# A change to a kernel

A Trainium2 kernel in raw Bass. Each change is traced through the code before it is run; then its result is given, and at the end why.

## The inputs

From the reference program:

~~~python
kernel_name = 'mk_conv_attn_hybrid_d4_conv_nhwc256_r4_5ef033'
~~~

The reference program's inputs, by name, type and shape:

~~~text
x: float32 [2, 16, 16, 64]
L0_conv_W_lk: float32 [64, 64]
L0_conv_W_rk: float32 [64, 64]
L0_conv_W_lv: float32 [64, 64]
L0_conv_W_rv: float32 [64, 64]
L0_conv_W_out: float32 [64, 64]
L0_conv_ln_agg_g: float32 [64]
L0_conv_ln_agg_b: float32 [64]
L0_conv_W1: float32 [64, 128]
L0_conv_b1: float32 [128]
L0_conv_W2: float32 [128, 64]
L0_conv_b2: float32 [64]
L0_conv_ln2_g: float32 [64]
L0_conv_ln2_b: float32 [64]
L1_conv_Wq: float32 [64, 64]
L1_conv_q_bias: float32 [64]
L1_conv_Wk: float32 [64, 64]
L1_conv_Wv: float32 [64, 64]
L1_conv_v_bias: float32 [64]
L1_conv_Wo: float32 [64, 64]
L1_conv_bo: float32 [64]
L2_attn_Wq: float32 [64, 512]
L2_attn_Wk: float32 [64, 512]
L2_attn_Wv: float32 [64, 512]
L2_attn_Wu: float32 [512, 64]
L2_attn_bu: float32 [64]
L2_ffn_Wr: float32 [64, 8]
L2_ffn_br: float32 [8]
L2_ffn_ln_g: float32 [8, 64]
L2_ffn_ln_b: float32 [8, 64]
L2_ffn_W1: float32 [8, 64, 256]
L2_ffn_b1: float32 [8, 256]
L2_ffn_W2: float32 [8, 256, 64]
L2_ffn_b2: float32 [8, 64]
L3_attn_norm_w: float32 [6, 64]
L3_attn_in_proj_w: float32 [6, 64, 256]
L3_attn_conv_w: float32 [6, 128, 4]
L3_attn_conv_b: float32 [6, 128]
L3_attn_x_proj_w: float32 [6, 128, 48]
L3_attn_dt_proj_w: float32 [6, 16, 128]
L3_attn_dt_proj_b: float32 [6, 128]
L3_attn_A_log: float32 [6, 128, 16]
L3_attn_D: float32 [6, 128]
L3_attn_out_proj_w: float32 [6, 128, 64]
L3_attn_norm_f_w: float32 [64]
L3_ffn_Wr: float32 [64, 8]
L3_ffn_br: float32 [8]
L3_ffn_W1: float32 [8, 64, 128]
L3_ffn_b1: float32 [8, 128]
L3_ffn_W2: float32 [8, 128, 64]
L3_ffn_b2: float32 [8, 64]
L3_ffn_gamma: float32 [64]
L3_ffn_beta: float32 [64]
~~~

## The kernel

This version passes the check below. Parts that the changes do not touch are left out, as marked.

~~~python
import math
from contextlib import ExitStack
import numpy as np
import concourse.bass as bass
from concourse import mybir
F32 = mybir.dt.float32
BF16 = mybir.dt.bfloat16
ALU = mybir.AluOpType
ACT = mybir.ActivationFunctionType
AX = mybir.AxisListType
P = 128
B, GRID, D = 2, 16, 64
N = GRID * GRID
HALF = N // P
# ... lines 15 to 18 left out
NL, DI, DS, RANK = 6, 128, 16, 16
SG = 4
NSG = DS // SG
UNITS = NL * B
# ... lines 23 to 28 left out
        self.at, self.size = {}, 0
# ... lines 30 to 32 left out
    def of(self, tensor, name, rows=P):
        a, n = self.at[name]
        return tensor[0:rows, a:a + n]
CONST = Columns([("ident", P), ("heads", P), ("pairs", P), ("rope", 4 * N),
# ... lines 37 to 46 left out
def hybrid(nc, x, const, w0, w1, w2, w3, w5, wm, rows, out):
    ctx = ExitStack()
    with ctx:
        def sb(name, shape, dt=F32):
            return ctx.enter_context(nc.sbuf_tensor(name, shape, dt))
# ... lines 52 to 54 left out
        def sem(name):
            if name not in sems:
                sems[name] = ctx.enter_context(nc.semaphore(name))
            return sems[name]
        cst = sb("cst", [P, CONST.size])
        w0t, w1t, w2t = sb("w0t", [P, W0.size]), sb("w1t", [P, W1.size]), sb("w2t", [P, W2.size])
        w3t, w5t = sb("w3t", [P, W3.size]), sb("w5t", [P, W5.size])
        cols = sb("cols", [P, NL, DS + 4])
        wxd, wout, wr = (sb(n, [P, NL, size]) for n, size in (("wxd", 96), ("wout", D), ("wr", RANK)))
        inz = sb("inz", [64, NL, P])
        part = lambda name, a=0, n=None: wm[:, :, WM.at[name][0] + a:WM.at[name][0] + (WM.at[name][1] if n is None else n)]            .rearrange("n p c -> p n c")
        rowt = sb("rowt", [P, ROWS.size])
        X = sb("X", [P, HALF, B, D])
        Y = sb("Y", [P, HALF, B, D])
        Z = sb("Z", [P, HALF, B, D])
        T2a = sb("T2a", [P, N])
        T2b = sb("T2b", [P, N])
        big = sb("big", [P, 6 * 4096])
        stats = sb("stats", [P, 9, NG, 6])
        mv = sb("mv", [P, 9, NG, 2])
        lnv = sb("lnv", [P, 9, NG])
        rstd = sb("rstd", [P, 9, NG])
        small = sb("small", [P, 512])
        b1e_t = sb("b1e", [P, 2 * NE])
        b1e = b1e_t[:]
        PS = ctx.enter_context(nc.psum_tensor("PS", [P, 8, 512], F32))
        ident = CONST.of(cst, "ident")
        rope = CONST.of(cst, "rope").rearrange("p (t n) -> p t n", t=4)
        lane_mask = sb("lane_mask", [P, 4])
        thr = sb("thr", [P, NE * NE])
        edge_heads = (0, 5, 2, 7, 1, 4, 3, 6)
        def row(name):
            n = ROWS.at[name][1]
            return ROWS.of(rowt, name).unsqueeze(1).to_broadcast([P, NG, n])
        def groups(tm):
            return tm[:].rearrange("p a b c -> p (a b) c")
        Xg, Yg, Zg = groups(X), groups(Y), groups(Z)
# ... lines 92 to 98 left out
        group_mask = sb("group_mask", [P, 4])
        sel, spread = sb("sel", [P, 2, P]), sb("spread", [P, 2, P])
# ... lines 101 to 132 left out
        rt = lambda n, size: big[:, 13312 + n:13312 + n + size]
# ... lines 134 to 138 left out
        two = lambda name, shape, dt=F32: [sb(f"{name}{n}", shape, dt) for n in range(2)]
        halves = lambda at, n, inner: [big[:, at + n * t:at + n * (t + 1)].rearrange("p (s n) -> p s n", n=inner)
                                       for t in range(2)]
        bsp = halves(0, 2 * SG * N, N)
        csp = halves(4096, 3 * SG * N, N)
        dbu = big[:, 10240:14336].rearrange("p (g s n) -> p g s n", g=NSG, s=SG)
        hst = big[:, 14336:18432].rearrange("p (g s n) -> p g s n", g=NSG, s=SG)
        hc = big[:, 18432:22528].rearrange("p (g s n) -> p g s n", g=NSG, s=SG)
        sp_a, sp_u, sp_v, sp_w, sp_l = (big[:, 22528 + N * n:22528 + N * (n + 1)] for n in range(5))
        unit_t = sb("unit_t", [P, 16 * N])
        uc, gz, dt, dtu, yg, tu, zs, zt = ([unit_t[:, N * (2 * n + t):N * (2 * n + t + 1)] for t in range(2)]
                                           for n in range(8))
# ... lines 151 to 157 stand in the diff
        dmat = winu
        wdt = sb("wdt", [P, NL, P])
        alog, amat = sb("alog", [P, NL, DS]), sb("amat", [P, NL, DS])
        bias = sb("bias", [96, P, 2], BF16)
        wrT, dtw = (unit_t[0:RANK, NL * P * n:NL * P * (n + 1)].rearrange("p (i n) -> p i n", i=NL) for n in range(2))
        braw, brest = sb("braw", [96, P, 2]), sb("brest", [96, P, 2])
        ssq, msq, rms = two("ssq", [P, 2]), two("msq", [P, 2]), two("rms", [P, 2])
        power_t, share_t = sb("power_t", [P, 1]), sb("share_t", [P, 1])
        sqs = sb("sqs", [P, HALF, D])
        eps_t, eps2_t, zero_t, quad_t = sb("eps_t", [P, 1]), sb("eps2_t", [P, 1]), sb("zero_t", [P, 64]), sb("quad_t", [P, 4])
# ... lines 168 to 170 left out
        yps, zps = PS[:, 6, 0:N], PS[:, 6, N:2 * N]
        ups, xd, dtp = PS[:, 7, 0:N], PS[0:96, 7, 0:N], PS[:, 7, N:2 * N]
# ... lines 173 to 178 left out
        def _(sp):
            xin = x.rearrange("b (a r) c d -> (r c) a b d", a=HALF)
            for a in range(HALF):
                sp.dma_start(X[:, a], xin[:, a]).then_inc(sem("ld_x"), 16)
            nid = CONST.at["rope"][0]
            sp.dma_start(cst[:, P:nid], const[:, P:nid]).then_inc(sem("ld_ident"), 16)
            sp.dma_start(w0t[:, 4 * P:], w0[:, 4 * P:]).then_inc(sem("ld_rows"), 16)
            sp.dma_start(rowt[:], rows.partition_broadcast(P)).then_inc(sem("ld_rows"), 16)
            sp.dma_start(cst[:, nid:], const[:, nid:]).then_inc(sem("ld_const"), 16)
            sp.dma_start(w1t[:], w1).then_inc(sem("ld_w1"), 16)
            sp.dma_start(w2t[:], w2).then_inc(sem("ld_w2"), 16)
            sp.dma_start(w3t[:], w3).then_inc(sem("ld_w3"), 16)
            sp.dma_start(wr[:], part("xp", 96)).then_inc(sem("ld_wr"), 16)
            sp.dma_start(dtw, part("dtw")[96:96 + RANK]).then_inc(sem("ld_wr"), 16)
            for to, name, n in ((wxd[:], "xp", 96), (wout[:], "out", D), (cols[:], "alog", DS + 4)):
                sp.dma_start(to, part(name, 0, n)).then_inc(sem("ld_ms"), 16)
            sp.dma_start(inz[:], part("inz")[0:64]).then_inc(sem("ld_ms"), 16)
            sp.dma_start(w5t[:], w5).then_inc(sem("ld_w5"), 16)
            sp.wait_ge(sem("m_rows"), 1)
            for n in range(3):
                sp.dma_start(braw[32 * n:32 * n + NL], wm[:, :, WM.at["cb"][0]:WM.at["cb"][0] + 2]).then_inc(sem("ld_brow"), 16)
            sp.wait_ge(sem("a_ws"), 4)
            sp.dma_start(wcv.rearrange("p i t n -> p i (t n)"), part("cw")).then_inc(sem("ld_mw"), 16)
            sp.dma_start(winu, part("inu")).then_inc(sem("ld_mw"), 16)
            sp.wait_ge(sem("x_wTs"), 1)
            sp.dma_start(routed, wT).then_inc(sem("x_routed"), 16)
            sp.wait_ge(sem("x_routed"), 16)
            for e in range(NE):
                sp.dma_start(wide[64 * (e % 2):64 * (e % 2) + 64, e // 2], routed[e].partition_broadcast(64))\
# ... lines 208 to 214 stand in the diff
                    to = bsp[b][:, SG * g:SG * (g + 1)] if g < 2 else csp[b][:, SG * (g - 2):SG * (g - 1)]
                    sp.dma_start(to.rearrange("p s n -> p (s n)"),
                                 spill[b, SG * g:SG * (g + 1)].rearrange("s n -> (s n)").partition_broadcast(P))\
                        .then_inc(sem(f"ld_B{b}{g + 2}" if g < 2 else f"ld_C{b}{g - 2}"), 16)
            oview = out.rearrange("b (a r) c d -> (r c) a b d", a=HALF)
            for a in range(HALF):
                sp.wait_ge(sem("result"), a + 1)
                sp.dma_start(oview[:, a], Z[:, a]).then_inc(sem("stored"), 16)
            sp.wait_ge(sem("stored"), 16 * HALF)
        @block.tensor
        def _(pe):
            def to_T2(src, dst, ready, count, done):
                pe.wait_ge(sem(ready), count)
                for a in range(HALF):
                    last = pe.transpose(dst[:, a * P:(a + 1) * P], half_tm(src, a), ident)
                last.then_inc(sem(done), 1)
            def by_batch(dst, weights, src):
                for b in range(B):
                    r = slice(64 * b, 64 * b + 64)
                    last = pe.matmul(dst(b), weights(r), src[r], start=True, stop=True)
                return last
            def spare(bank, count):
                for _ in range(count):
                    pe.matmul(PS[:, bank, N:2 * N], ident, CONST.of(cst, "rope")[:, 0:N], start=True, stop=True)
# ... lines 239 to 246 left out
            for n in range(2):
                last = pe.transpose(PS[:, 4, n * P:(n + 1) * P], sel[:, n], ident)
            last.then_inc(sem("e_selT"), 1)
            for i, c in enumerate(strips):
# ... lines 251 to 260 left out
            for i, c in enumerate(strips):
                r = slice(32 * (c // 2), 32 * (c // 2) + 32)
# ... lines 263 to 267 left out
            for a in range(GRID):
# ... lines 269 to 273 left out
                last = pe.matmul(PS[:, 5, 0:32 * SUMMED].rearrange("p (c q) -> p c q", c=SUMMED), ident,
# ... lines 275 to 283 left out
            for name, r, at in (("q", 0, PS[:, 0, 0:256]), ("k", 64, PS[:, 3, 0:256]), ("v", 0, PS[:, 0, 256:512])):
                for c in range(4):
                    last = pe.transpose(at[:, c * D:(c + 1) * D], W2.of(w2t, name)[r:r + 64, c * P:(c + 1) * P],
                                        ident[r:r + 64, r:r + 64])
            last.then_inc(sem("a_w"), 1)
            pe.wait_ge(sem("ld_wr"), 32)
            for n in range(NL):
                last = pe.transpose(PS[0:RANK, 4 + n // 4, (n % 4) * P:(n % 4 + 1) * P], wr[:, n], ident)
            last.then_inc(sem("m_wp"), 1)
            to_T2(Y, PS[:, 2, 0:N], "ln_out", 1, "turned")
# ... lines 294 to 321 left out
            pe.matmul(PS[:, 6, 0:2], CONST.of(cst, "pairs"), mv[:, 8, 0, 0:2], start=True, stop=True).then_inc(
# ... lines 323 to 337 left out
            def r_scores(p):
# ... lines 339 to 345 left out
                for a in range(2):
                    for t, h in enumerate(pair):
                        r = slice(64 * b + 32 * (h // 4), 64 * b + 32 * (h // 4) + 32)
                        one = pe.matmul(PS[:, 2 * (p % 2) + t, a * N:(a + 1) * N], qm[r, h % 4, a * P:(a + 1) * P],
                                        roped[r, 1], start=True, stop=True)
                        if a == 1:
                            one.then_inc(sem("h_score"), 1)
# ... lines 353 to 395 left out
            def a_scores(p):
# ... lines 397 to 402 left out
                for a in range(2):
                    for t in range(2):
                        r = slice(64 * t, 64 * t + 64)
                        one = pe.matmul(PS[:, 2 * (p % 2) + t, a * N:(a + 1) * N], qs[r, c, b, a * P:(a + 1) * P],
                                        T2[b][r], start=True, stop=True)
                        if a == 1:
                            one.then_inc(sem("h_score"), 1)
# ... lines 410 to 428 left out
            for i in range(HEADS + 1):
                p, t = divmod(i, 2)
                if i < HEADS:
# ... lines 432 to 434 left out
                    for a in range(2):
                        for m in range(2):
                            last = pe.transpose(PS[:, 6 + t, m * N + a * P:m * N + (a + 1) * P],
                                                probs[:, i % SLOTS, a, m * P:(m + 1) * P], ident)
# ... lines 439 to 469 left out
            to_T2(Y, PS[:, 2, 0:N], "ln_norm", 5, "turned")
# ... lines 471 to 500 left out
            for g in range(NG):
                a, b = divmod(g, B)
                last = pe.transpose(PS[0:NE, 3, b * N + a * P:b * N + (a + 1) * P], rt(64 + g * NE, NE), ident)
# ... lines 504 to 513 left out
            columns = [slice(b * N + a * P, b * N + (a + 1) * P) for a in range(HALF) for b in range(B)]
# ... lines 515 to 518 left out
            for g in range(NG):
                last = pe.matmul(PS[:, 5, g * D:(g + 1) * D], yT[:, 0, columns[g]], CONST.of(cst, "fold"),
                                 start=True, stop=True)
            last.then_inc(sem("x_out"), 1)
            def prep_transpose(u):
# ... lines 524 to 530 stand in the diff
                pe.wait_ge(sem("m_ht"), u + 1)
# ... lines 532 to 544 stand in the diff
                        col = first + 2 * c + s
                        last = pe.matmul(PS[:, 4 + c, s * N:(s + 1) * N], pick_b[:, col:col + 1].to_broadcast([96, P]),
# ... lines 547 to 553 stand in the diff
                pe.wait_ge(sem("m_dbu"), 2 * u + 1)
                replicate(u, SG)
# ... lines 556 to 577 stand in the diff
                    pe.wait_ge(sem("m_dt"), u + 2)
                if u >= 2:
                    pe.wait_ge(sem("m_ycp"), u - 1)
                pe.matmul(hidp, ident, Y[:, :, b], start=True, stop=False)
                pe.wait_ge(sem("m_gate"), u + 1)
# ... lines 583 to 620 stand in the diff
            for b in range(B):
                for a in range(HALF):
                    last = pe.matmul(PS[64 * b:64 * b + 64, 1, 16:17], Y[:, a, b], share_t[:], start=(a == 0), stop=(a == 1))
            last.then_inc(sem("y_mean"), 1)
            pe.wait_ge(sem("y_mean"), 2)
# ... lines 626 to 646 left out
            pe.matmul(PS[:, 5, 0:2 * P].rearrange("p (a c) -> p a c", a=HALF), y_ones,
                      y_b2w.unsqueeze(1).to_broadcast([NE, HALF, P]), start=True, stop=False)
            pe.wait_ge(sem("y_ys"), 1)
            for a in range(HALF):
                last = pe.matmul(PS[:, 5, a * P:(a + 1) * P], T2b[:, a * P:(a + 1) * P], ident,
# ... lines 652 to 654 left out
        def _(v):
            seen = [0]
            def ln_mean(j, src):
                for g in range(NG):
                    v.bn_stats(stats[:, j, g], src[:, g]).then_inc(sem("ln_stats"), 1)
# ... lines 660 to 664 left out
            def ln_scale(n, j, src, dst):
                v.wait_ge(sem("ln_rstd"), n)
                v.tensor_tensor(dst, src, rstd[:, j].unsqueeze(2).to_broadcast([P, NG, D]), ALU.mult)\
                    .then_inc(sem("ln_norm"), 1)
            def ln(n, j, src, dst, gain=None, shift=None):
                ln_mean(j, src)
                mean = mv[:, j, :, 0:1].to_broadcast([P, NG, D])
                if gain is None:
                    chain(v.tensor_tensor(dst, src, mean, ALU.subtract))
                else:
                    chain(v.tensor_tensor(dst, src, mean, ALU.subtract))
# ... lines 676 to 688 left out
            v.tensor_reduce(group_mask[:], ident.rearrange("p (k q) -> p k q", k=4), AX.X, ALU.add)
            v.wait_ge(sem("e_proj"), 2)
            v.wait_ge(sem("e_projs"), 1)
            for i, c in enumerate(strips):
                l = PS[:, 1, 0:N].rearrange("p (x a) -> p a x", a=GRID)[:, :, 2 * c:2 * c + 2]
                r = proj[:, 1].rearrange("p (a y) -> p a y", a=GRID)
                v.tensor_tensor(strip(lkrk, i).rearrange("p a (x y) -> p a x y", y=GRID),
                                l.unsqueeze(3).to_broadcast([P, GRID, 2, GRID]),
                                r.unsqueeze(2).to_broadcast([P, GRID, 2, GRID]), ALU.mult).then_inc(sem("e_lkrk"), 1)
            v.wait_ge(sem("e_score"), 1)
            chain(v.tensor_reduce(edge_max, PS[:, 3].rearrange("p (a q) -> p q a", a=GRID), AX.X, ALU.max))
            v.tensor_tensor(shifted.rearrange("p (a q) -> p a q", a=GRID), PS[:, 3].rearrange("p (a q) -> p a q", a=GRID),
                            edge_max.unsqueeze(1).to_broadcast([P, GRID, 32]), ALU.subtract).then_inc(sem("e_shift"), 1)
# ... lines 702 to 740 left out
            v.scalar_tensor_tensor(small[:, 5:6], small[:, 2:3], small[:, 2:3], small[:, 3:4],
                                   ALU.mult, ALU.subtract).then_inc(sem("g_var"), 1)
# ... lines 743 to 747 left out
            for t in range(2):
                v.wait_ge(sem("r_proj"), t + 1)
                for s in range(2):
                    src = PS[:, t, s * N:(s + 1) * N]
# ... lines 752 to 759 left out
            chain(v.tensor_scalar(thr[:], CONST.of(cst, "before"), -1e-30, None, ALU.mult))
# ... lines 761 to 763 left out
            for a in range(HALF):
                v.tensor_tensor(vpad[:, a, :, :, 0:8],
                                PS[:, 2, a * P:(a + 1) * P].rearrange("p (b h e) -> p b h e", b=B, h=H8),
                                vb.unsqueeze(1).to_broadcast([P, B, H8, 8]), ALU.add).then_inc(sem("r_vs"), 1)
# ... lines 768 to 846 left out
            chain(v.tensor_tensor(Zg, Xg, mv[:, 3, :, 0:1].to_broadcast([P, NG, D]), ALU.subtract))
# ... lines 848 to 857 left out
            def over(ap, n=NG):
                return ap.unsqueeze(2).to_broadcast([P, n, NE])
            def softmax_shift(dst, src, top, n):
                chain(v.tensor_reduce(top, per(src, n), AX.X, ALU.max))
                chain(v.tensor_tensor(per(dst, n), per(src, n), over(top, n), ALU.subtract))
            def rank_of(rank, p, n, gap):
                sh = [P, n, NE, NE]
                mine = per(p, n).unsqueeze(3).to_broadcast(sh)
                other = per(p, n).unsqueeze(2).to_broadcast(sh)
                view = gap.rearrange("p (g e j) -> p g e j", g=n, e=NE)
                least = thr[:].rearrange("p (e j) -> p e j", e=NE).unsqueeze(1).to_broadcast(sh)
                chain(v.tensor_tensor(view, other, mine, ALU.subtract))
# ... lines 870 to 875 left out
            def top2(mask, p, n, gt, eq):
                sh = [P, n, NE, NE]
                mine = per(p, n).unsqueeze(3).to_broadcast(sh)
                other = per(p, n).unsqueeze(2).to_broadcast(sh)
                view = lambda t: t.rearrange("p (g e j) -> p g e j", g=n, e=NE)
                before = CONST.of(cst, "before").rearrange("p (e j) -> p e j", e=NE).unsqueeze(1).to_broadcast(sh)
# ... lines 882 to 890 left out
            for b in range(B):
                chain(v.tensor_tensor(lg.rearrange("p (a b e) -> p a b e", a=HALF, b=B)[:, :, b],
                                      PS[:, b, 32:48].rearrange("p (a e) -> p a e", a=HALF),
                                      ROWS.of(rowt, "br2").unsqueeze(1).to_broadcast([P, HALF, NE]), ALU.add))
# ... lines 895 to 915 left out
            for n in range(2):
                v.wait_ge(sem("x_out"), n + 1)
                chain(v.tensor_tensor(Xg, Xg, PS[:, 4 + n, 0:NG * D].rearrange("p (g c) -> p g c", g=NG), ALU.add))
            ln_mean(5, Xg)
# ... lines 920 to 928 stand in the diff
            v.wait_ge(sem("ln_norm"), 7)
            v.memset(PS[:, 0:4].rearrange("p c (s n) -> p (c s) n", n=N)[:, :, 0:1], 0.0)
            flat = lambda t: t.rearrange("p s n -> p (s n)")
            def prep_uc(u):
                v.wait_ge(sem("m_tu"), u + 1)
                v.scalar_tensor_tensor(uc[u % 2], tu[u % 2], 1.0, ups, ALU.add, ALU.mult).then_inc(sem("m_uc"), 1)
            def prep_dt(u):
                b = u % 2
# ... lines 937 to 942 stand in the diff
                v.scalar_tensor_tensor(dtu[b], dt[b], 0.5, uc[b], ALU.mult, ALU.mult).then_inc(sem("m_dtu"), 1)
            def gate(u):
                v.wait_ge(sem("m_y"), u + 1)
                v.wait_ge(sem("m_gz"), u + 1)
                v.tensor_tensor(yg[u % 2], yps, gz[u % 2], ALU.mult).then_inc(sem("m_gate"), 1)
            def drive(u, g):
                v.wait_ge(sem("m_BC"), 3 * u + g + 1)
                if g == 0:
                    v.wait_ge(sem("m_dtu"), u + 1)
                v.tensor_tensor(dbu[:, g], dtu[u % 2].unsqueeze(1).to_broadcast([P, SG, N]), BCv, ALU.mult)\
                    .then_inc(sem("m_dbu"), 1)
            def scan(u, g):
# ... lines 955 to 961 stand in the diff
                g = NSG - 1
                v.wait_ge(sem("m_h"), u * NSG + g + 1)
                v.wait_ge(sem("m_BC"), 3 * u + 3)
                for h in range(2):
                    s = slice(2 * h, 2 * h + 2)
                    v.tensor_tensor(hc[:, g, s], hst[:, g, s], BCv[:, s], ALU.mult).then_inc(sem("m_hc3"), 1)
# ... lines 968 to 976 stand in the diff
                if u + 1 < UNITS:
                    prep_uc(u + 1)
                scan(u, 2)
                scan(u, 3)
                weigh_last(u)
            scaled = hs2[0][:].rearrange("p a (b e) -> p a b e", b=B)
            normf = ROWS.of(rowt, "normf").unsqueeze(1).to_broadcast([P, HALF, D])
            power = small[:, 0:4].rearrange("p (a b) -> p a b", b=B)
            def final_square(b):
                chain(v.tensor_tensor(Z[:, :, b], Y[:, :, b], Y[:, :, b], ALU.mult))
                v.tensor_reduce(power[:, :, b], Z[:, :, b], AX.X, ALU.add).then_inc(sem("n_sum"), 1)
            def final_gain(b):
                chain(v.tensor_tensor(scaled[:, :, b], Y[:, :, b], normf, ALU.mult))
            v.wait_ge(sem("m_ycp"), UNITS - 1)
            final_square(0)
            final_gain(0)
            gate(UNITS - 1)
            v.wait_ge(sem("m_ycp"), UNITS)
# ... lines 995 to 997 left out
            chain(v.tensor_tensor(Zg, hs2[0][:].rearrange("p a (b e) -> p (a b) e", b=B),
                                  small[:, 8:12].unsqueeze(2).to_broadcast([P, NG, D]), ALU.mult))
# ... lines 1000 to 1007 left out
            chain(v.tensor_tensor(per(lg, B), per(PS[:, 1, 0:B * NE], B),
                                  br.unsqueeze(1).to_broadcast([P, B, NE]), ALU.add))
# ... lines 1010 to 1017 left out
            chain(v.tensor_tensor(per(lg, B), per(pr, B), load.unsqueeze(1).to_broadcast([P, B, NE]), ALU.mult))
# ... lines 1019 to 1029 left out
            for h in range(2):
                few = slice(4 * h, 4 * h + 4)
                v.tensor_tensor(w2w[:, :, few], w2y[:, few].unsqueeze(1).to_broadcast([P, B, 4, D]),
                                per(wts, B)[:, :, few].unsqueeze(3).to_broadcast([P, B, 4, D]),
                                ALU.mult).then_inc(sem("y_w2w"), 1)
            chain(v.tensor_tensor(per(lg[0:NE], B), per(wts[0:NE], B),
                                  ident[0:NE, 0:NE].unsqueeze(1).to_broadcast([NE, B, NE]), ALU.mult))
            chain(v.tensor_reduce(sc2[0:NE], per(lg[0:NE], B), AX.X, ALU.add))
            chain(v.tensor_tensor(y_b2w.rearrange("p (b c) -> p b c", b=B),
                                  W5.of(w5t, "b2", NE).unsqueeze(1).to_broadcast([NE, B, D]),
                                  sc2[0:NE].unsqueeze(2).to_broadcast([NE, B, D]), ALU.mult))
# ... lines 1041 to 1048 left out
            for g in range(NG):
                v.scalar_tensor_tensor(Zg[:, g], Yg[:, g], mv[:, 7, g, 0:1], gamma, ALU.subtract, ALU.mult)\
# ... lines 1051 to 1058 left out
        def _(act):
            act.dma_start(cst[:, 0:P], const[:, 0:P]).then_inc(sem("ld_x"), 16)
# ... lines 1061 to 1063 left out
            def root(n, j, aggr, twice=None):
# ... lines 1065 to 1071 left out
                act.activation(rstd[:, j], lnv[:, j], ACT.Exp, scale=-0.5).then_inc(sem("ln_rstd"), 1)
# ... lines 1073 to 1080 left out
            act.activation(expd, shifted, ACT.Exp, scale=8.0 ** -0.5).then_inc(sem("e_exp"), 1)
# ... lines 1082 to 1095 left out
            for at, to, scale in ((0, wqk, D ** -0.5), (256, wvu, 1.0)):
                copy(to.rearrange("p c t d -> p t c d"), PS[:, 0:2, at:at + 256].rearrange("p t (c d) -> p t c d", c=4),
                     scale=scale).then_inc(sem("a_ws"), 1)
            act.wait_ge(sem("m_wp"), 2)
            copy(wdt[:].rearrange("p (j i) n -> p j (i n)", j=3), PS[:, 7:4:-1, N:2 * N], scale=0.5).then_inc(sem("m_wdt"), 1)
            act.wait_ge(sem("g_var"), 1)
            act.activation(small[:, 6:7], small[:, 5:6], ACT.Ln, scale=-1.0, bias=eps_t[:]).then_inc(sem("g_log"), 1)
            act.wait_ge(sem("g_log"), 1)
            act.activation(small[:, 7:8], small[:, 6:7], ACT.Exp, scale=-0.5).then_inc(sem("g_rstd"), 1)
# ... lines 1105 to 1122 left out
            def edge_root(b):
# ... lines 1124 to 1127 left out
                act.activation(of(rstd[:, 2]), of(lnv[:, 2]), ACT.Exp, scale=-0.5).then_inc(sem("ln_rstd"), 1)
            act.wait_ge(sem("tables"), 3)
            act.wait_ge(sem("r_rope"), 1)
            for k in range(4):
                copy(qm[:, k], roped[:, 0], scale=lane_mask[:, k:k + 1]).then_inc(sem("r_qm"), 1)
            act.wait_ge(sem("ld_ms"), 64)
            act.activation(alog[:], cols[:, :, 0:DS], ACT.Exp).then_inc(sem("m_alog"), 1)
# ... lines 1135 to 1157 left out
            act.activation(lnv[:, 8], mv[:, 5, :, 1], ACT.Ln, scale=1.0 + EPS, bias=eps2_t[:]).then_inc(sem("u0_rate"), 1)
            act.wait_ge(sem("u0_rate"), 1)
            act.activation(rstd[:, 8], lnv[:, 8], ACT.Exp, scale=-0.5).then_inc(sem("u0_rate"), 1)
            root(7, 5, 5)
            def prep_norm(u):
                b = u % 2
                for a in range(HALF):
                    last = act.activation(sqs[:, a], hidp[:, a] if u >= 2 else Y[:, a, b], ACT.Square, scale=D ** -0.5,
                                          accum_out=ssq[b][:, a:a + 1])
                last.then_inc(sem("m_ssq"), 1)
            def keep_residual(u):
                act.activation(Y[:, :, u % 2], hidp, ACT.Copy).then_inc(sem("m_ycp"), 1)
            def prep_hs(u):
                b = u % 2
# ... lines 1172 to 1188 stand in the diff
            def prep_zs(u):
                act.wait_ge(sem("m_in"), 2 * u + 2)
                act.activation(zs[u % 2], zps, ACT.Copy).then_inc(sem("m_zs"), 1)
            def prep_z(u):
                b = u % 2
                act.wait_ge(sem("m_zs"), u + 1)
                act.activation(zt[b], zs[b], ACT.Tanh, scale=0.5).then_inc(sem("m_zt"), 1)
                act.wait_ge(sem("m_zt"), 2 * u + 1)
                act.activation(zt[b], zt[b], ACT.Copy, scale=0.5, bias=0.5).then_inc(sem("m_zt"), 1)
            def prep_xd(u):
# ... lines 1199 to 1212 stand in the diff
                if some[0] == 0:
                    act.wait_ge(sem("m_dt"), u + 1)
                    if u or g >= 2:
                        act.wait_ge(sem("m_h"), u * NSG + g - 1)
                for n in some:
                    col = SG * g + n
                    one = act.activation(da[g % 2][:, n, 1:N], dt[u % 2][:, 1:N], ACT.Exp, scale=amat[:, u // 2, col:col + 1])
                if some[-1] == SG - 1:
                    one.then_inc(sem("m_da"), 1)
            prep_ht(0)
            act.preload_act_table_set("exp_and_others")
            prep_tu(0)
            act.wait_ge(sem("ln_norm"), 7)
            prep_norm(1)
            prep_zs(0)
# ... lines 1228 to 1264 stand in the diff
            act.wait_ge(sem("n_sum"), 2)
            act.activation(small[:, 4:8], small[:, 0:4], ACT.Ln, scale=1.0 / D, bias=eps_t[:])\
                .then_inc(sem("n_log"), 1)
            act.wait_ge(sem("n_log"), 1)
            act.activation(small[:, 8:12], small[:, 4:8], ACT.Exp, scale=-0.5).then_inc(sem("n_rstd"), 1)
# ... lines 1270 to 1273 left out
            for n in range(2):
                act.wait_ge(sem("y_shift"), n + 1)
                for b in range(B):
                    e = slice(b * NE, (b + 1) * NE)
# ... lines 1278 to 1288 left out
        def _(pool):
            pool.memset(braw[:], 0.0).then_inc(sem("m_rows"), 1)
            for to, value in ((turn_t, LOG_T), (shift_t, LOG_N), (logs_t, math.log(LOG_S))):
                pool.memset(to, value)
            pool.memset(zero_t[:], 0.0)
            pool.memset(power_t[:], -0.5)
# ... lines 1295 to 1300 stand in the diff
            for g in range(2, 4):
                pool.wait_ge(sem("tables"), g - 1)
                pool.tensor_tensor(lane_mask[:], lane_mask[:], lanes[:, g], ALU.add).then_inc(sem("tables"), 1)
            pool.memset(sel[:], 0.0).then_inc(sem("tables"), 1)
            pool.wait_ge(sem("tables"), 4)
            heads = CONST.of(cst, "heads").rearrange("p (h e) -> p h e", h=16)[:, :, 0]
            for n in range(2):
                pool.tensor_copy(sel[:, n].rearrange("p (k m) -> p k m", k=4)[:, :, 16 * n:16 * n + 16],
                                 heads.unsqueeze(1).to_broadcast([P, 4, 16])).then_inc(sem("tables"), 1)
            pool.wait_ge(sem("e_projs"), 2)
            for i, c in enumerate(strips):
                l = proj[:, 2].rearrange("p (x a) -> p a x", a=GRID)[:, :, 2 * c:2 * c + 2]
                r = proj[:, 3].rearrange("p (a y) -> p a y", a=GRID)
                pool.tensor_tensor(strip(lvrv, i).rearrange("p a (x y) -> p a x y", y=GRID),
                                   l.unsqueeze(3).to_broadcast([P, GRID, 2, GRID]),
                                   r.unsqueeze(2).to_broadcast([P, GRID, 2, GRID]), ALU.mult)\
# ... lines 1317 to 1320 left out
            for n, size in enumerate((128, 64)):
                pool.wait_ge(sem("tables"), 7 + n)
                pool.tensor_tensor(shifted[:, 0:size], shifted[:, 0:size], shifted[:, size:2 * size], ALU.add)\
# ... lines 1324 to 1327 left out
            pool.tensor_tensor(lane_rate.rearrange("p (k q) -> p k q", k=4), edge_rate.unsqueeze(1).to_broadcast([P, 4, 32]),
                               group_mask[:].unsqueeze(2).to_broadcast([P, 4, 32]), ALU.mult).then_inc(sem("tables"), 1)
            number = edge_num.rearrange("p (k n q) -> p n k q", k=4, n=2)
            for i in range(6, 8):
                t = 12 + 3 * (i - 6)
                one = ev[:, 512 * i:512 * (i + 1)]
                pool.wait_ge(sem("e_ev"), i + 1)
                for n, size in enumerate((256, 128, 64)):
                    if n:
                        pool.wait_ge(sem("tables"), t + n)
                    pool.tensor_tensor(one[:, 0:size], one[:, 0:size], one[:, size:2 * size], ALU.add)\
                        .then_inc(sem("tables"), 1)
                pool.wait_ge(sem("tables"), t + 3)
                pool.tensor_tensor(number[:, 1, i - 4], one[:, 0:32], one[:, 32:64], ALU.add).then_inc(sem("e_num"), 1)
            for b in range(B):
                pool.memset(ht[b][:], 0.0)
            pool.wait_ge(sem("e_o"), 2)
            pool.memset(vpad, 0.0).then_inc(sem("r_vs"), 1)
            pool.wait_ge(sem("ld_w3"), 16)
# ... lines 1347 to 1352 stand in the diff
            pool.wait_ge(sem("m_split"), 1)
            pool.wait_ge(sem("m_wp"), 1)
            pool.tensor_tensor(brest[:], braw[:], bias[:], ALU.subtract).then_inc(sem("m_split"), 1)
            pool.wait_ge(sem("m_split"), 2)
# ... lines 1357 to 1359 left out
            pool.tensor_tensor(brest[64:96], brest[64:96], bias[64:96], ALU.subtract).then_inc(sem("m_split"), 1)
# ... lines 1361 to 1365 left out
            for h in range(2):
                i = slice(3 * h, 3 * h + 3)
                pool.tensor_tensor(wcv[:, i], wcv[:, i], winu[:, i].unsqueeze(2).to_broadcast([P, 3, 2, P]), ALU.mult)\
# ... lines 1369 to 1371 left out
            pool.tensor_scalar(cols[:, :, DS + 2:DS + 3], cols[:, :, DS + 2:DS + 3], 0.5, None, ALU.mult).then_inc(sem("m_split"), 1)
            pool.wait_ge(sem("m_split"), 6)
            pool.tensor_tensor(dmat, ident.unsqueeze(1).to_broadcast([P, NL, P]),
                               cols[:, :, DS + 2:DS + 3].to_broadcast([P, NL, P]), ALU.mult).then_inc(sem("m_weights"), 1)
            pool.wait_ge(sem("m_alog"), 1)
            pool.tensor_tensor(amat[:], zero_t[:, 0:1].unsqueeze(2).to_broadcast([P, NL, DS]), alog[:], ALU.subtract)\
                .then_inc(sem("m_weights"), 1)
            def prep_rms(u):
                b = u % 2
                pool.wait_ge(sem("m_ssq"), u)
                pool.tensor_tensor(msq[b][:], ssq[b][:], eps_t[:].to_broadcast([P, 2]), ALU.add).then_inc(sem("m_rms"), 1)
                pool.wait_ge(sem("m_rms"), 2 * u - 1)
                pool.tensor_tensor(rms[b][:], msq[b][:], power_t[:].to_broadcast([P, 2]), ALU.pow).then_inc(sem("m_rms"), 1)
            def prep_gz(u):
# ... lines 1386 to 1398 stand in the diff
                pool.wait_ge(sem("m_dtu"), u + 1)
                if u:
# ... lines 1401 to 1426 stand in the diff
    part = lambda name, rows=P: CONST.of(c, name, rows)
    r = np.arange(P)
    part("ident")[:] = np.eye(P)
    part("heads")[:] = r[:, None] // 8 == r[None, :] // 8
# ... lines 1431 to 1434 left out
    scale = 8.0 ** -0.5
    part("rope")[:] = np.concatenate([cos * scale, sin * scale, cos, sin], axis=1)
# ... lines 1437 to 1449 left out
def packed(columns, parts):
    out = np.zeros((P, columns.size), np.float32)
    for name, value in parts.items():
# ... lines 1453 to 1455 left out
def laid_out(i):
# ... lines 1457 to 1481 left out
    for n in range(NL):
# ... lines 1483 to 1488 left out
        layers.append(packed(WM, {
            "inu": twice(m["in_proj_w"][n][:, :DI]), "cw": cw, "inz": m["in_proj_w"][n][:, DI:],
# ... lines 1491 to 1497 left out
    return {"x": np.ascontiguousarray(i["x"]), "const": constants(), "w0": w0, "w1": w1, "w2": w2, "w3": w3,
            "w5": w5, "wm": np.stack(layers), "rows": rows}
# ... lines 1500 to 1509 left out
~~~

## The check

Each version is built for the chip and then run in the instruction-level simulator with its race detector on. The run must end, and the outputs must be finite and agree with the reference within bounds. A version can fail by a data race, a semaphore race, a deadlock, NaN or inf, wrong values, a read of memory that it has not written, or a refusal by the build. The simulator fills memory that was never written with NaN and refuses most reads of bytes that still belong to an earlier tile. The race detector takes semaphore waits and drains, with what follows from them, as order. Queue order serves between TensorE's matmuls and transposes, except in the row-tile case below; on another engine it does not order a compute instruction's write after an earlier compute instruction's read, whatever the distance. It also counts as data races, when nothing orders them, two engines on one PSUM bank and 32-partition quadrant, reads included; two matmuls from different row tiles of one tiling mode into one bank and quadrant; and two Pool instructions in which different Q7 cores both read or both write the same 16 partitions, the cores being counted from each operand's start partition. A wait on an engine's compute instruction covers its earlier compute instructions. Most reads of SBUF or PSUM bytes last written under another tensor's name are refused, padding included.

## Change 1, to the kernel above

~~~diff
--- before.py
+++ after.py
@@ -151,7 +151,8 @@
         ht = two("ht", [P, N + 4])
         hs2 = two("hs2", [P, HALF, P])
         xds, stack = two("xds", [96, N]), two("stack", [96, N], BF16)
-        rest = sb("rest", [64, N])
+        moved = sb("moved", [P, P + 1])
+        less = sb("less", [96, 2, 96], BF16)
         pick_b = sb("pick_b", [96, 32], BF16)
         wcv = w2t[:, 0:NL * 2 * P].rearrange("p (i t n) -> p i t n", i=NL, t=2)
         winu = w0t[:, 0:NL * P].rearrange("p (i n) -> p i n", i=NL)
@@ -208,7 +209,7 @@
                     .then_inc(sem(f"x_wide{e // 4}"), 16)
             for u in range(UNITS):
                 b = u % 2
-                sp.wait_ge(sem("m_xs"), 3 * u + 1)
+                sp.wait_ge(sem("m_xs"), 4 * u + 1)
                 sp.dma_start(spill[b], xds[b][2 * SG:7 * SG, :]).then_inc(sem("st_B"), 16)
                 sp.wait_ge(sem("st_B"), 16 * (u + 1))
                 for g in range(5):
@@ -524,7 +525,12 @@
                 b = u % 2
                 pe.wait_ge(sem("m_hs"), u + 1)
                 for a in range(HALF):
-                    last = pe.transpose(PS[:, 7, a * P:(a + 1) * P], hs2[b][:, a], ident)
+                    one = hs2[b][:, a, 0:D]
+                    pe.matmul(PS[0:D, 7, a * P:(a + 1) * P], one, ident, start=True, stop=True)
+                    if a == 0:
+                        last = pe.matmul(PS[D:P, 7, 0:P + 1], one, moved[:], start=True, stop=True)
+                    else:
+                        last = pe.matmul(PS[D:P, 7, P + 1:N], one, ident[:, 0:P - 1], start=True, stop=True)
                 last.then_inc(sem("m_tr"), 1)
             def prep_in(u):
                 i, b = divmod(u, 2)
@@ -532,13 +538,20 @@
                 pe.matmul(ups, bias[:, :, 0], pick_b[:, i:i + 1].to_broadcast([96, N]), start=True, stop=False)
                 pe.matmul(ups, wcv[:, i, 0], ht[b][:, 3:3 + N], start=False, stop=False)
                 pe.matmul(ups, wcv[:, i, 1], ht[b][:, 1:1 + N], start=False, stop=True).then_inc(sem("m_in"), 1)
-                pe.matmul(zps, inz[:, i], ht[b][0:64, 3:3 + N], start=True, stop=True).then_inc(sem("m_in"), 1)
+                pe.matmul(zps, inz[:, i], ht[b][0:64, 3:3 + N], start=(u == 0), stop=True, skip_group_check=True)\
+                    .then_inc(sem("m_in"), 1)
             def prep_x(u):
                 i, b = divmod(u, 2)
                 pe.wait_ge(sem("m_uc"), u + 1)
                 pe.matmul(dtp, bias[:, :, 1], pick_b[:, i:i + 1].to_broadcast([96, N]), start=True, stop=False)
                 pe.matmul(dtp, wdt[:, i], uc[b], start=False, stop=True)
                 pe.matmul(xd, wxd[:, i], uc[b], start=True, stop=True).then_inc(sem("m_xd"), 1)
+            def take_away(u, n):
+                pe.wait_ge(sem("m_xs"), 4 * u + 2 + n)
+                if n == 0:
+                    pe.wait_ge(sem("m_sp"), 4 * u + 1)
+                pe.matmul(xd, less[:, n], stack[u % 2][:], start=False, stop=True, skip_group_check=True)\
+                    .then_inc(sem("m_less"), 1)
             def replicate(u, first):
                 for c in range(2):
                     for s in range(2):
@@ -547,7 +560,7 @@
                                          stack[u % 2][:], start=True, stop=True)
                 last.then_inc(sem("m_BC"), 1)
             def spread_first(u):
-                pe.wait_ge(sem("m_stack"), u + 1)
+                pe.wait_ge(sem("m_xs"), 4 * u + 4)
                 pe.wait_ge(sem("m_hc3"), 2 * u)
                 replicate(u, 0)
             def spread_second(u):
@@ -556,22 +569,27 @@
             def spread_last(u):
                 pe.wait_ge(sem("m_dbu"), 2 * u + 2)
                 replicate(u, DS + 3 * SG)
-            def sum_skip(u, zs_of=None):
+            def sum_skip(u):
                 i, b = divmod(u, 2)
                 pe.wait_ge(sem("m_gate"), u)
+                pe.wait_ge(sem("m_zs"), u + 1)
+                pe.matmul(yps, dmat[:, i], uc[b], start=True, stop=True)
+            def sum_y(u, g, zs_of=None):
+                pe.wait_ge(sem("m_hc"), 4 * u + g + 1)
                 if zs_of is not None:
                     pe.wait_ge(sem("m_zs"), zs_of + 1)
-                pe.matmul(yps, dmat[:, i], uc[b], start=True, stop=False)
-            def sum_y(u, g):
-                pe.wait_ge(sem("m_hc"), 3 * u + g + 1)
                 for s in range(SG):
-                    pe.matmul(yps, ident, hc[:, g, s], start=False, stop=False)
+                    pe.matmul(yps, ident, hc[:, g, s], start=False, stop=True, skip_group_check=True)
+            def sum_third(u, h):
+                pe.wait_ge(sem("m_hc"), 4 * u + 3 + h)
+                for s in range(2 * h, 2 * h + 2):
+                    last = pe.matmul(yps, ident, hc[:, 2, s], start=False, stop=True, skip_group_check=True)
+                return last
             def sum_last(u):
                 for h in range(2):
                     pe.wait_ge(sem("m_hc3"), 2 * u + h + 1)
                     for s in range(2 * h, 2 * h + 2):
-                        last = pe.matmul(yps, ident, hc[:, NSG - 1, s], start=False, stop=(s == SG - 1))
-                last.then_inc(sem("m_y"), 1)
+                        pe.matmul(yps, ident, hc[:, NSG - 1, s], start=False, stop=True, skip_group_check=True)
             def out_proj(u):
                 i, b = divmod(u, 2)
                 if u + 1 < UNITS:
@@ -583,38 +601,52 @@
                 for a in range(HALF):
                     last = pe.matmul(hidp[:, a], yg[b][:, a * P:(a + 1) * P], wout[:, i], start=False, stop=(a == HALF - 1))
                 last.then_inc(sem("m_hid"), 1)
+            def idle_turns(count):
+                for _ in range(count):
+                    pe.matmul(PS[:, 6, N:2 * N], zero_t[:, 0:1].to_broadcast([P, P]), CONST.of(cst, "rope")[:, 0:N],
+                              start=False, stop=True, skip_group_check=True)
             def keep_awake(count, bank=5):
                 for _ in range(count):
                     pe.matmul(PS[:, bank, N:2 * N], ident, CONST.of(cst, "rope")[:, 0:N], start=True, stop=True)
             keep_awake(7, 6)
+            pe.wait_ge(sem("m_moved"), 4)
             prep_transpose(0)
             keep_awake(1)
             pe.wait_ge(sem("m_weights"), 5)
             prep_in(0)
             keep_awake(3)
             prep_x(0)
-            keep_awake(7)
+            take_away(0, 0)
+            keep_awake(1)
+            take_away(0, 1)
+            keep_awake(5)
+            spread_first(0)
             for u in range(UNITS):
                 more = u + 1 < UNITS
                 if u:
-                    sum_y(u - 1, 2)
                     sum_last(u - 1)
-                spread_first(u)
-                if u:
+                    sum_third(u - 1, 1).then_inc(sem("m_y"), 1)
                     out_proj(u - 1)
                 spread_second(u)
+                sum_skip(u)
                 if more:
-                    keep_awake(2, 6)
+                    idle_turns(2)
                     prep_transpose(u + 1)
-                    prep_in(u + 1)
                 spread_last(u)
                 if more:
+                    prep_in(u + 1)
                     prep_x(u + 1)
-                sum_skip(u, u + 1 if more else None)
-                sum_y(u, 0)
+                sum_y(u, 0, u + 1 if more else None)
+                if more:
+                    take_away(u + 1, 0)
                 sum_y(u, 1)
-            sum_y(UNITS - 1, 2)
+                if more:
+                    take_away(u + 1, 1)
+                sum_third(u, 0)
+                if more:
+                    spread_first(u + 1)
             sum_last(UNITS - 1)
+            sum_third(UNITS - 1, 1).then_inc(sem("m_y"), 1)
             out_proj(UNITS - 1)
             spare(1, 5)
             to_T2(Y, PS[:, 0, 0:N], "ln_norm", 8, "turned")
@@ -920,9 +952,7 @@
             chain(v.tensor_tensor(Yg, Xg, mv[:, 5, :, 0:1].to_broadcast([P, NG, D]), ALU.subtract))
             v.wait_ge(sem("u0_rate"), 2)
             first = rstd[:, 8].rearrange("p (a b) -> p a b", b=B)[:, :, 0]
-            v.tensor_tensor(hs2[0][:].rearrange("p a (c e) -> p a c e", c=2),
-                            Y[:, :, 0].unsqueeze(2).to_broadcast([P, HALF, 2, D]),
-                            first.unsqueeze(2).unsqueeze(3).to_broadcast([P, HALF, 2, D]), ALU.mult)\
+            v.tensor_tensor(hs2[0][:, :, 0:D], Y[:, :, 0], first.unsqueeze(2).to_broadcast([P, HALF, D]), ALU.mult)\
                 .then_inc(sem("m_hs"), 1)
             v.wait_ge(sem("m_hs"), 1)
             ln_scale(7, 5, Yg, Yg)
@@ -937,6 +967,7 @@
                 v.wait_ge(sem("m_sp"), 4 * u + 4)
                 v.scalar_tensor_tensor(sp_l, sp_w, LOG_D / LOG_S, sp_u, ALU.add, ALU.mult).then_inc(sem("m_poly"), 1)
                 v.wait_ge(sem("m_poly"), u + 1)
+                v.wait_ge(sem("m_xs"), 4 * u + 4)
                 v.scalar_tensor_tensor(dt[b], dtp, 0.0, sp_l, ALU.max, ALU.add).then_inc(sem("m_dt"), 1)
                 v.wait_ge(sem("m_dt"), u + 1)
                 v.wait_ge(sem("m_uc"), u + 1)
@@ -955,7 +986,7 @@
                 v.wait_ge(sem("m_dbu" if g < 2 else "m_dbu_pool"), 2 * u + g % 2 + 1)
                 v.wait_ge(sem("m_da"), u * NSG + g + 1)
                 if u and g < NSG - 1:
-                    v.wait_ge(sem("m_hc"), 3 * (u - 1) + g + 1)
+                    v.wait_ge(sem("m_hc"), 4 * (u - 1) + (g + 1 if g < 2 else 4))
                 v.tensor_tensor_scan(flat(hst[:, g]), flat(da[g % 2]), flat(dbu[:, g]),
                                      0.0, ALU.mult, ALU.add).then_inc(sem("m_h"), 1)
             def weigh_last(u):
@@ -968,9 +999,9 @@
             prep_uc(0)
             for u in range(UNITS):
                 prep_dt(u)
+                drive(u, 0)
                 if u:
                     gate(u - 1)
-                drive(u, 0)
                 scan(u, 0)
                 drive(u, 1)
                 scan(u, 1)
@@ -1172,17 +1203,12 @@
                 act.wait_ge(sem("m_rms"), 2 * u)
                 for a in range(HALF):
                     src = hidp[:, a] if u >= 2 else Y[:, a, b]
-                    last = act.activation(hs2[b][:, a].rearrange("p (c e) -> p c e", c=2),
-                                          src.unsqueeze(1).to_broadcast([P, 2, D]), ACT.Copy,
-                                          scale=rms[b][:, a:a + 1])
+                    last = act.activation(hs2[b][:, a, 0:D], src, ACT.Copy, scale=rms[b][:, a:a + 1])
                 last.then_inc(sem("m_hs"), 1)
             def prep_ht(u):
                 act.wait_ge(sem("m_tr"), u + 1)
-                for c in range(2):
-                    r = slice(64 * c, 64 * c + 64)
-                    last = act.activation(ht[u % 2][r, 3 + c:3 + c + N], ups[r], ACT.Copy,
-                                          scale=cols[r, u // 2, DS + 3:DS + 4])
-                last.then_inc(sem("m_ht"), 1)
+                act.activation(ht[u % 2][:, 3:3 + N], ups, ACT.Copy, scale=cols[:, u // 2, DS + 3:DS + 4])\
+                    .then_inc(sem("m_ht"), 1)
             def prep_tu(u):
                 act.wait_ge(sem("m_in"), 2 * u + 1)
                 act.activation(tu[u % 2], ups, ACT.Tanh, scale=0.5).then_inc(sem("m_tu"), 1)
@@ -1199,14 +1225,15 @@
                 act.wait_ge(sem("m_xd"), u + 1)
                 act.activation(xds[u % 2][:], xd, ACT.Copy, scale=0.5).then_inc(sem("m_xs"), 1)
                 act.activation(stack[u % 2][:], xd, ACT.Copy, scale=0.5).then_inc(sem("m_xs"), 1)
-            def prep_middle(u):
-                act.wait_ge(sem("m_rest"), u + 1)
-                act.activation(stack[u % 2][0:64], rest[:], ACT.Copy).then_inc(sem("m_xs"), 1)
+            def prep_part(u, n):
+                act.wait_ge(sem("m_less"), 2 * u + n)
+                act.activation(stack[u % 2][:], xd, ACT.Copy, scale=0.5).then_inc(sem("m_xs"), 1)
             def prep_softplus(u):
                 act.activation(sp_a, dtp, ACT.Abs).then_inc(sem("m_sp"), 1)
                 act.wait_ge(sem("m_sp"), 4 * u + 1)
                 act.activation(sp_v, sp_a, ACT.Tanh, scale=LOG_K, bias=turn_t).then_inc(sem("m_sp"), 1)
                 act.activation(sp_u, sp_a, ACT.Exp, scale=-1.0, bias=logs_t).then_inc(sem("m_sp"), 1)
+                prep_part(u, 1)
                 act.wait_ge(sem("m_sp"), 4 * u + 2)
                 act.activation(sp_w, sp_v, ACT.Tanh, scale=LOG_M, bias=shift_t).then_inc(sem("m_sp"), 1)
             def decay(u, g, some):
@@ -1228,37 +1255,40 @@
             prep_hs(1)
             prep_xd(0)
             prep_softplus(0)
-            prep_middle(0)
             prep_z(0)
+            prep_part(0, 2)
             act.wait_ge(sem("m_weights"), 5)
             every = range(SG)
             for u in range(UNITS):
                 more = u + 1 < UNITS
                 decay(u, 0, every)
+                decay(u, 1, every[0:3])
                 if u:
                     act.wait_ge(sem("m_hid"), u)
                 if u and more:
                     prep_norm(u + 1)
                 if u:
                     keep_residual(u - 1)
-                decay(u, 1, every[0:2])
+                decay(u, 1, every[3:4])
                 if u and more:
                     prep_hs(u + 1)
-                decay(u, 1, every[2:4])
+                decay(u, 2, every[0:1])
                 if more:
                     prep_ht(u + 1)
-                decay(u, 2, every[0:3])
+                decay(u, 2, every[1:3])
                 if more:
                     prep_tu(u + 1)
                 decay(u, 2, every[3:4])
                 if more:
                     prep_zs(u + 1)
-                decay(u, 3, every)
+                decay(u, 3, every[0:2])
                 if more:
                     prep_xd(u + 1)
+                decay(u, 3, every[2:4])
+                if more:
                     prep_softplus(u + 1)
-                    prep_middle(u + 1)
                     prep_z(u + 1)
+                    prep_part(u + 1, 2)
             act.preload_act_table_set("natural_log_exp_and_others")
             act.wait_ge(sem("m_hid"), UNITS)
             keep_residual(UNITS - 1)
@@ -1295,6 +1325,8 @@
             pool.memset(share_t[:], 1.0 / N)
             pool.memset(eps2_t[:], EPS * EPS).then_inc(sem("consts"), 1)
             pool.memset(eps_t[:], EPS).then_inc(sem("consts"), 1)
+            pool.memset(moved[:, 0:1], 0.0)
+            pool.memset(less[:], 0.0)
             pool.wait_ge(sem("ld_ident"), 16)
             lanes = CONST.of(cst, "heads").rearrange("p (g k e) -> p g k e", g=4, k=4)[:, :, :, 0]
             pool.tensor_tensor(lane_mask[:], lanes[:, 0], lanes[:, 1], ALU.add).then_inc(sem("tables"), 1)
@@ -1347,6 +1379,12 @@
             for e in range(NE):
                 pool.tensor_scalar(w1g[:, e * HID2:(e + 1) * HID2], W3.of(w3t, "w1")[:, e * HID2:(e + 1) * HID2],
                                    W3.of(w3t, "g")[:, e:e + 1], None, ALU.mult).then_inc(sem("x_w1g"), 1)
+            pool.tensor_copy(moved[:, 1:P + 1], ident).then_inc(sem("m_moved"), 1)
+            for t, (n, r) in enumerate(((0, 32), (0, 64), (1, 64))):
+                pool.wait_ge(sem("m_moved"), t + 1)
+                pool.tensor_scalar(less[r:r + 32, n, r:r + 32], ident[r:r + 32, r:r + 32], -2.0, None, ALU.mult)\
+                    .then_inc(sem("m_moved"), 1)
+            pool.wait_ge(sem("m_moved"), 4)
             pool.tensor_copy(pick_b[:], CONST.of(cst, "pick")[0:96])
             pool.wait_ge(sem("ld_brow"), 48)
             pool.tensor_copy(bias[:], braw[:]).then_inc(sem("m_split"), 1)
@@ -1386,13 +1424,6 @@
                 b = u % 2
                 pool.wait_ge(sem("m_zt"), 2 * u + 2)
                 pool.tensor_tensor(gz[b], zs[b], zt[b], ALU.mult).then_inc(sem("m_gz"), 1)
-            def prep_split(u):
-                b = u % 2
-                pool.wait_ge(sem("m_xs"), 3 * u + 2)
-                pool.tensor_tensor(rest[:], xds[b][0:64], stack[b][0:64], ALU.subtract).then_inc(sem("m_rest"), 1)
-                pool.wait_ge(sem("m_xs"), 3 * u + 3)
-                pool.tensor_tensor(stack[b][32:64], rest[32:64], stack[b][32:64], ALU.subtract).then_inc(sem("m_stack"), 1)
-                pool.wait_ge(sem("m_stack"), u + 1)
             def drive(u, g):
                 b = u % 2
                 pool.wait_ge(sem(f"ld_B{b}{g}"), 16 * (u // 2 + 1))
@@ -1401,26 +1432,27 @@
                     pool.wait_ge(sem("m_h"), (u - 1) * NSG + g + 1)
                 pool.tensor_tensor(dbu[:, g], dtu[b].unsqueeze(1).to_broadcast([P, SG, N]),
                                    bsp[b][:, SG * (g - 2):SG * (g - 1)], ALU.mult).then_inc(sem("m_dbu_pool"), 1)
-            def weigh(u, g):
+            def weigh(u, g, parts=1):
                 pool.wait_ge(sem(f"ld_C{u % 2}{g}"), 16 * (u // 2 + 1))
                 pool.wait_ge(sem("m_h"), u * NSG + g + 1)
                 if u:
                     pool.wait_ge(sem("m_y"), u)
-                pool.tensor_tensor(hc[:, g], hst[:, g], csp[u % 2][:, SG * g:SG * (g + 1)], ALU.mult)\
-                    .then_inc(sem("m_hc"), 1)
+                for n in range(parts):
+                    s, size = SG // parts * n, SG // parts
+                    pool.tensor_tensor(hc[:, g, s:s + size], hst[:, g, s:s + size],
+                                       csp[u % 2][:, SG * g + s:SG * g + s + size], ALU.mult).then_inc(sem("m_hc"), 1)
             prep_rms(1)
-            prep_split(0)
             prep_gz(0)
             for u in range(UNITS):
                 more = u + 1 < UNITS
                 drive(u, 2)
                 if u and more:
                     prep_rms(u + 1)
+                weigh(u, 0)
                 drive(u, 3)
-                for g in range(3):
-                    weigh(u, g)
+                weigh(u, 1)
+                weigh(u, 2, 2)
                 if more:
-                    prep_split(u + 1)
                     prep_gz(u + 1)
 def constants():
     c = np.zeros((P, CONST.size), np.float32)
~~~

### Trace

**Step 1, hunks in order.**
- SBUF: `rest` [64,N] fp32 goes (1024 B); `moved` [P,129] fp32 (516 B) and `less` [96,2,96] bf16 (384 B) arrive.
- SP: spill waits `m_xs` 4u+1, was 3u+1.
- PE `prep_transpose`: four matmuls into bank 7 replace two transposes, the lower half shifted by one column.
- PE `prep_in`: `zps` (bank 6) uses `start=(u == 0)`. New `take_away` accumulates into `xd` (bank 7) and increments `m_less`.
- PE: `spread_first` waits `m_xs` 4u+4. `sum_skip`, `sum_y`, `sum_third`, `sum_last` regroup `yps`; `m_y` moves after `sum_third(.,1)`.
- PE: `idle_turns` on bank 6; the loop is reordered.
- DVE: `hs2[0]` half written; `prep_dt` gets an `m_xs` wait; `scan` waits on `m_hc` with 4 per unit; `gate` goes after `drive(u,0)`.
- ACT: `prep_hs` narrowed, `prep_ht` made one activation; `prep_part` replaces `prep_middle`; `decay` pieces move.
- Pool: builds `moved`, `less`; `prep_split` removed; `weigh` in parts.

**Step 2, space.** SBUF changes by 900 − 1024 B, a shrinkage. The semaphores `m_rest` and `m_stack` go, `m_moved` and `m_less` come.

**Step 3, Pool tables.** Is a block write ordered after the whole `less` memset? `less[32:64]` counts cores from partition 32, so core 0 writes what core 2 cleared. Between them stands `pool.wait_ge(sem("m_moved"), t + 1)`, met at t=0 by the `moved` copy, which follows the memset; a wait covers earlier instructions. Blocks (0,64) and (1,64) wait for 2 and 3. The full-width reads of `ident` later, such as `dmat`, follow `pool.wait_ge(sem("m_moved"), 4)`. The load of `ident` was awaited before PE's transposes with it, which precede `e_o`, and Pool waits `e_o` 2. PE waits `m_moved` 4 before `prep_transpose(0)`; PE's first `take_away` lies behind it.

**Step 4, shifted transpose.** `moved` is a zero column, then identity. Lower half, a=0: columns 0..128 hold 0, h[0]..h[127]. For a=1, `PS[D:P, 7, P + 1:N]` is 127 columns, and `ident[:, 0:P - 1]` yields h[128]..h[254]. Thus lower column k = h[k−1]. Old code stored lower h[j] at `ht` column 4+j, the same. Old column 259 held h[255]; reads end at 3+N−1 = 258. Columns 1 and 2 keep Pool's memset zeros, and that memset precedes `m_moved`, hence `m_tr` and `prep_ht`. Each output is a single `start=True` matmul, so cleared bits harm nothing. Outputs start at partitions 0 and 64 with K=128: different column tiles, one row tile. Only `hs2[..., 0:D]` is read, and both writers write it. The later `scaled` use of `hs2[0]` writes halves b=0 and b=1 before the full read.

**Step 5, does `zps` accumulate onto garbage?** At u=0, `keep_awake(7, 6)` leaves ident·rope there, but `start=True` overwrites. In iteration u, `sum_skip(u)` has `start=True` with 128 output rows: by the Trainium skill's PSUM page, this clears bits for the whole 2 KiB bank in all written quadrants. The first idle turn then overwrites `zps` with 0·rope = 0, the second adds 0, and `prep_in(u+1)` adds its product to 0. `zero_t` is memset early, and rope is finite. `prep_in(u+1)` no longer clears bits, so `sum_y(u, 0)` with `start=False` finds `yps` bits set and adds to the skip term.

**Step 6, bank 6 between engines.** `sum_skip(u)` waits `m_gate` u (DVE's reads through u−1) and `m_zs` u+1 (ACT's `zps` read). `idle_turns` follows it. After `prep_in(u+1)`, ACT reads `zps`; the next PE write of bank 6 is `sum_y(u, 0, u + 1)`, which waits `m_zs` u+2. Between them `prep_x` writes bank 7. `gate(u)` waits `m_y`; PE's next bank 6 write waits for that gate.

**Step 7, the three-part split.** `xd` is started for 96 rows, so its bits are set when `less` is added. Stage 0: stack = bf16(xd/2). `less[:,0]` takes 2·stack from rows 32..95; stage 1 stores hi, mid, mid. `less[:,1]` takes 2·mid from 64..95; stage 2 stores hi, mid, lo. The old order was mid, lo, hi; `pick_b` is left out in its constants, but the bias split also uses three blocks through it, and a sum over blocks is order-free. `xds` is copied before any subtraction.

**Step 8, bank 7 and stack counts.** `m_xs` gains 4 per unit. u=0: take 0 waits 2 and `m_sp` 1 (Abs has read `dtp`); part 1 waits `m_less` 1; take 1 waits `m_xs` 3; part 2 waits `m_less` 2. u=5: waits 22, `m_sp` 21, `m_less` 11, 23, 12. u=11: 46, 45, 23, 47, 24. DVE's `dtp` read waits 4u+4, after ACT's last `xd` read. `hidp`'s place is left out; banks 0 to 6 look full, so bank 7 is assumed. `out_proj(u-1)` waits `m_dt` u+1 and stands behind `spread_first(u)` with its `m_xs` 4u+4. `prep_transpose(u+1)` waits `m_hs`, after ACT's `hidp` reads. With u=0 there is no `out_proj`: `spread_second(0)` waits `m_dbu` 1, which follows `prep_dt(0)`, so DVE has left bank 7.

**Step 9, `m_hc` and reuse.** Each unit gives 4 increments: g0, g1, g2 halves. `sum_third` waits 4u+3 and 4u+4. `scan(u,2)` waits 4(u−1)+4, others g+1: `hst` is free. `hc` rewriting waits `m_y` u, now issued after every `hc` read. `hst[:,3]`, read by `weigh_last(u-1)` on the same DVE, is rewritten behind `drive(u,0)`'s `m_BC` 3u+1, which PE issues after `m_hc3` 2u. The same wait protects `dbu[:,0]` and banks 4, 5. `csp[b]` reloading follows `m_xd`, behind PE's `sum_third(u-2,1)`.

**Step 10, moved decays.** `decay(u,1,0:3)` waits `m_h` 4u, the scan that last read that slot. Slot 0 at g=2 waits `scan(u,0)`. `gz` reuse by Pool follows ACT's `m_hid` wait, thus the gate.

**Step 11, is there a cycle?** Iteration u: DVE `drive(u,0)` needs `spread_first(u)`, already issued; gate needs `sum_last(u-1)` and `m_hc` 4u, which Pool gave earlier. `out_proj` frees ACT; `prep_hs` needs Pool's `prep_rms`, behind only `drive(u,2)`. PE `spread_last` needs `drive(u,1)`, then `prep_in` needs ACT's `prep_ht`, reachable after `scan(u,0)`. `prep_part(u+1,1)` needs `sum_y(u,0)` and so Pool's `weigh(u,0)`; part 2 needs `weigh(u,1)`, which needs `scan(u,1)`. `spread_first(u+1)` needs `weigh_last(u)`, whose decays precede `prep_softplus(u+1)`. At the start, Pool's `prep_rms(1)` and `prep_gz(0)` need only ACT's steps. No cycle appears.

**Step 12, weighing.** No fault was found. The riskiest new access is the `zps` accumulation with no start; the `start=True` of `sum_skip(u)` followed by the zero-weight `idle_turns(2)` closes it. Residual doubt sits in the hidden `hidp` and `pick` lines. The forecast is a pass.

Verdict before the run: it passes the check (chance of passing: 87 in 100).

### Result

The version passed the check. It also gave the right result on a Trainium2 chip.

## Why change 1 passed

A near version failed with a data race:

~~~text
RaceCondition: Serialization hazard (Pool instruction with Q7 core 2 reading SBUF partitions 32-47 then Pool instruction with Q7 core 0 reading SBUF partitions 32-47): the earlier instruction is Pool instruction #55 and engine Pool is only synchronized with Pool instructions through #43 when the current instruction issues; two Q7 cores both reading, or both writing, the same 16 SBUF partitions at the same time can corrupt data and hang the Pool engine (seen on trn2 hardware). Make the Pool engine wait for the earlier instruction's completion before it issues the current one.
Earlier instruction:
[cut]
~~~

From that version to this one:

~~~diff
--- before.py
+++ after.py
@@ -574,5 +574,5 @@
                 pe.wait_ge(sem("m_gate"), u)
                 pe.wait_ge(sem("m_zs"), u + 1)
-                pe.matmul(yps, dmat[:, i], uc[b], start=True, stop=False)
+                pe.matmul(yps, dmat[:, i], uc[b], start=True, stop=True)
             def sum_y(u, g, zs_of=None):
                 pe.wait_ge(sem("m_hc"), 4 * u + g + 1)
@@ -580,9 +580,9 @@
                     pe.wait_ge(sem("m_zs"), zs_of + 1)
                 for s in range(SG):
-                    pe.matmul(yps, ident, hc[:, g, s], start=False, stop=False, skip_group_check=True)
+                    pe.matmul(yps, ident, hc[:, g, s], start=False, stop=True, skip_group_check=True)
             def sum_third(u, h):
                 pe.wait_ge(sem("m_hc"), 4 * u + 3 + h)
                 for s in range(2 * h, 2 * h + 2):
-                    last = pe.matmul(yps, ident, hc[:, 2, s], start=False, stop=(s == SG - 1), skip_group_check=True)
+                    last = pe.matmul(yps, ident, hc[:, 2, s], start=False, stop=True, skip_group_check=True)
                 return last
             def sum_last(u):
@@ -590,5 +590,5 @@
                     pe.wait_ge(sem("m_hc3"), 2 * u + h + 1)
                     for s in range(2 * h, 2 * h + 2):
-                        pe.matmul(yps, ident, hc[:, NSG - 1, s], start=False, stop=False, skip_group_check=True)
+                        pe.matmul(yps, ident, hc[:, NSG - 1, s], start=False, stop=True, skip_group_check=True)
             def out_proj(u):
                 i, b = divmod(u, 2)
@@ -1381,7 +1381,9 @@
                                    W3.of(w3t, "g")[:, e:e + 1], None, ALU.mult).then_inc(sem("x_w1g"), 1)
             pool.tensor_copy(moved[:, 1:P + 1], ident).then_inc(sem("m_moved"), 1)
-            for n, r in ((0, 32), (0, 64), (1, 64)):
+            for t, (n, r) in enumerate(((0, 32), (0, 64), (1, 64))):
+                pool.wait_ge(sem("m_moved"), t + 1)
                 pool.tensor_scalar(less[r:r + 32, n, r:r + 32], ident[r:r + 32, r:r + 32], -2.0, None, ALU.mult)\
                     .then_inc(sem("m_moved"), 1)
+            pool.wait_ge(sem("m_moved"), 4)
             pool.tensor_copy(pick_b[:], CONST.of(cst, "pick")[0:96])
             pool.wait_ge(sem("ld_brow"), 48)
~~~

The easiest place to break is Pool's build of `less`. `pool.tensor_copy(moved[:, 1:P + 1], ident)` reads from partition 0, so core 2 reads partitions 32-47. The first block reads `ident[32:64, 32:64]`, so core 0 reads them. The near version had no wait there and was stopped with exactly these cores and partitions. The message was cut, so the copy being #55 is likely, not shown.

The deciding rule comes from the message: two Q7 cores may not read, or write, the same 16 partitions unless Pool waits for the earlier instruction. The GPSIMD page adds that consecutive Pool instructions are no barrier between cores.

This version puts `pool.wait_ge(sem("m_moved"), t + 1)` before each block, with counts 1, 2 and 3. The first also covers the memset of `less`, which Pool's earlier waits on `tables` had already put before the first block write. `pool.wait_ge(sem("m_moved"), 4)` then separates the last block, where core 0 reads 64-79, from the `pick_b` copy, where core 4 reads them.

Another new risk, `zps` without a start, holds because `sum_skip(u)` clears bank 6's bits with `start=True`, the first of `idle_turns(2)` overwrites that half with zeros and the second adds zero, after which `prep_in(u + 1)` adds onto zero.

The trace in hindsight. The forecast was right. Step 3 decided the Pool risk: it quoted the per-block wait and the wait for 4. It argued the first wait from writes into `less`, though, and spoke of reads of `ident` only for later full-width ones such as `dmat`. The read overlap of the `moved` copy with the first block, which is what the near run reported, was not named, nor was the `pick_b` copy as the next start-0 read. Steps 5 and 6 closed the accumulation in bank 6. Step 8 guessed the bank of `hidp`, step 7 relied on the unprinted pick constants, and step 3 used an `e_o` increment that is left out. The pass settles these doubts as to the outcome, without showing where `hidp` lies.

To carry over. When Pool instructions are added whose operands start at different partitions, recount the Q7 cores for reads as well as writes, including reads of a constant table, against every Pool instruction before or after, not only the adjacent ones, and find the wait or explicit drain between each pair in which different cores both read, or both write, the same 16 partitions.
